# A change to a kernel

A Trainium2 kernel in raw Bass. Each change is traced through the code before it is run; then its result is given, and at the end why.

## The inputs

From the reference program:

~~~python
kernel_name = 'mk_decoder_postln_d1_seqx_r4_6bf86f'
~~~

The reference program's inputs, by name, type and shape:

~~~text
x: float32 [16, 100, 512]
ctx_512: float32 [16, 361, 128]
L0_attn_Wq: float32 [512, 512]
L0_attn_bq: float32 [512]
L0_attn_Wk: float32 [128, 512]
L0_attn_bk: float32 [128]
L0_attn_Wv: float32 [128, 512]
L0_attn_bv: float32 [128]
L0_attn_Wo: float32 [512, 512]
L0_attn_bo: float32 [512]
L0_xattn_Wq: float32 [512, 512]
L0_xattn_Wkv_expand: float32 [1024, 128]
L0_xattn_Wout: float32 [512, 512]
L0_ffn_gate_w: float32 [8, 512]
L0_ffn_expert_w: float32 [8, 512, 512]
L0_ffn_expert_b: float32 [8, 512]
~~~

## The kernel

This version passes the check below. Parts that the changes do not touch are left out, as marked.

~~~python
from contextlib import ExitStack
import concourse.bass as bass
from concourse import mybir
F32 = mybir.dt.float32
F32R = mybir.dt.float32r
U32 = mybir.dt.uint32
ALU = mybir.AluOpType
ACT = mybir.ActivationFunctionType
AX_X = mybir.AxisListType.X
B, T, D, P = 16, 100, 512, 128
KC = D // P
HQ, HKV, HD = 32, 8, 16
J = HQ // HKV
XH, XD = 16, 32
XC = 4
KVW = HKV * HD
QKW = D + KVW
QKVW = D + 2 * KVW
E = 8
EPS = 1e-5
SELF_SCALE = HD ** -0.5
CROSS_SCALE = XD ** -0.5
VPITCH = P + HD
XRECIPS = 6
GB = 4
NG = B // GB
GT = GB * T
LO = 32
def build_decoder(nc, x, xT, ctxT, w_qkv, b_qkv, w_o, b_o, w_xkv, w_xq, w_xo, w_gate, w_exp, b_exp,
                  rope_cos, rope_sin, ident_c, select_c, causal_c, causal_t_c, expert_ids_c, out):
    with ExitStack() as ctx:
        def sb(name, shape, dt=F32, stack=ctx):
# ... lines 33 to 37 left out
        const_ready = sem("const_ready")
# ... lines 39 to 53 left out
        roped_cos = sem("roped_cos")
# ... lines 55 to 93 left out
        xqt_high = sem("xqt_high")
        xqt_split = sem("xqt_split")
# ... lines 96 to 102 left out
        stx_done = sem("stx_done")
        expx_done = sem("expx_done")
        pvx_done = sem("pvx_done")
        xrecip_done = sem("xrecip_done")
# ... lines 107 to 154 left out
        banks = ctx.enter_context(nc.psum_tensor("banks", [P, 8, 512], F32))
        PJ = [banks[:, 0, :], banks[:, 1, :]]
        PT = [banks[:, 2, :], banks[:, 3, :]]
        PU = [banks[:, 4, :], banks[:, 5, :]]
        PO = [banks[:, 6, :], banks[:, 7, :]]
        TB = [banks[:, i, :] for i in (2, 3, 0, 1)]
# ... lines 161 to 180 left out
        ident_r = sb("ident_r", [P, P], F32R)
        minus_half = sb("minus_half", [T, 1])
        eps_col = sb("eps_col", [T, 1])
        def three_passes(out, a_hi, a_lo, b_hi, b_lo, first=True, last=True):
            nc.tensor.matmul(out, a_hi, b_hi, start=first, stop=False)
            nc.tensor.matmul(out, a_hi, b_lo, start=False, stop=False)
            return nc.tensor.matmul(out, a_lo, b_hi, start=False, stop=last)
        with ExitStack() as attn:
            def asb(name, shape, dt=F32):
                return sb(name, shape, dt, attn)
            weights = [("qkv", w_qkv, KC, QKVW), ("o", w_o, KC, D), ("xkv", w_xkv, 1, 2 * D),
                       ("xq", w_xq, KC, D), ("xo", w_xo, KC, D)]
# ... lines 193 to 195 left out
            landing, at = {}, 0
            for n, _, kc, m in weights:
                if at + kc * m > B * D:
                    at = 0
                landing[n] = w_landing[:, at:at + kc * m].rearrange("p (c m) -> p c m", c=kc)
# ... lines 201 to 212 stand in the diff
            xT_hi = asb("xT_hi", [P, KC, T], F32R)
            xT_lo = asb("xT_lo", [P, KC, T], F32R)
            qk = asb("qk", [T, QKW])
            rot_c = asb("rot_c", [T, QKW])
            rot_s = asb("rot_s", [T, QKW])
            q_parts = asb("q_parts", [T, HQ, 2, HD], F32R)
            k_parts = asb("k_parts", [T, 2, HKV, 2, HD], F32R)
            qT = asb("qT", [P, 2, J, T], F32R)
            kT = asb("kT", [P, 2, 2, 4, T], F32R)
            v_wide = asb("v_wide", [T, 2, 4, VPITCH])
# ... lines 223 to 229 stand in the diff
            norms = asb("norms", [T, 2, 10])
            (stats, moments, var_eps, rstd), (ystats, ymoments, yvar_eps, yrstd) = (
                (norms[:, n, 0:6], norms[:, n, 6:8], norms[:, n, 8:9], norms[:, n, 9:10]) for n in range(2))
            x1 = asb("x1", [T, D])
# ... lines 234 to 237 left out
            x1T_hi = asb("x1T_hi", [P, KC, T], F32R)
            x1T_lo = asb("x1T_lo", [P, KC, T], F32R)
            xq_tok = asb("xq_tok", [T, D])
            xk_oT = asb("xk_oT", [P, D])
# ... lines 242 to 253 stand in the diff
            summed_y = rot_c[:, 0:D]
            oxT_hi = asb("oxT_hi", [P, KC, T], F32R)
            oxT_lo = asb("oxT_lo", [P, KC, T], F32R)
            def chunked(src):
# ... lines 258 to 266 left out
            with nc.Block() as block:
                @block.sync
                def _(sp):
# ... lines 270 to 284 left out
                    for dst, src in ((ident, ident_c), (bias_qkv, b_qkv), (cos_t, rope_cos), (sin_t, rope_sin),
                                     (bias_o, b_o), (select_in, select_c), (causal_in, causal_c), (causal_t_in, causal_t_c)):
# ... lines 287 to 292 left out
                    load_weight("xo", w_xo)
                    def step(it, self_, cross, outp, more):
# ... lines 295 to 300 left out
                def _(act):
                    def copy(dst, src):
                        return nc.scalar.activation(dst, src, ACT.Copy)
                    def split_weight(n):
                        act.wait_ge(w_loaded[n], 16)
                        copy(w_hi[n][:], landing[n]).then_inc(w_high, 1)
                    def split_x(b):
                        act.wait_ge(xT_loaded, 16 * b + 16)
                        act.wait_ge(kv_done, b)
                        copy(xT_hi[:], xT_in[:]).then_inc(x_high, 1)
                    def copy_kT(b):
                        act.wait_ge(kt_done, b + 1)
                        for strip in range(4):
                            rows = slice(32 * strip, 32 * strip + 32)
                            copy(kT[rows, :, :, strip, :], PO[0][rows, 0:4 * T].rearrange("p (s h t) -> p s h t", s=2, h=2))\
                                .then_inc(kt_read, 1)
                    def high_qk(b):
                        act.wait_ge(roped, b + 1)
                        copy(q_parts[:, :, 0, :], qk[:, 0:D].rearrange("t (h d) -> t h d", d=HD))\
                            .then_inc(q_high, 1)
                        for dup in range(2):
                            copy(k_parts[:, 0, :, dup, :], qk[:, D:QKW].rearrange("t (h d) -> t h d", d=HD))\
                                .then_inc(k_high, 1)
                    split_x(0)
                    split_weight("qkv")
                    act.wait_ge(const_loaded, 16 * 8)
                    copy(ident_r[:], ident[:]).then_inc(const_ready, 1)
                    copy(select[:], select_in[:]).then_inc(const_ready, 1)
# ... lines 329 to 335 stand in the diff
                        if self_:
                            for n in range(2):
                                act.wait_ge(qt_done, 2 * b + n + 1)
                                copy(qT[:, n], PJ[n][:, 0:4 * T]).then_inc(qt_read, 1)
                        if cross:
                            act.wait_ge(x1t_done, c + 1)
                            copy(x1T_hi[:], PO[1][:, 0:KC * T]).then_inc(x1t_high, 1)
                            act.wait_ge(xk_done, c + 1)
                            copy(xk_tok[:], PU[1][0:T, :]).then_inc(xk_copied, 1)
                            act.wait_ge(xv_done, c + 1)
                            copy(xv_wide[:, :, 0:XD], PJ[1][0:T, :].rearrange("t (h d) -> t h d", d=XD))\
                                .then_inc(xv_copied, 1)
                        if self_:
                            act.wait_ge(ctx_loaded, 16 * b + 16)
                            copy(cT_hi[:], cT_in[:]).then_inc(c_high, 1)
                        if more:
                            split_x(b + 1)
                        if cross:
                            act.wait_ge(xq_done, c + 1)
                            copy(xq_tok[:], PJ[0][0:T, :]).then_inc(xq_copied, 1)
                        if outp:
                            act.wait_ge(cross_norm, 4 * y + 4)
# ... lines 358 to 364 stand in the diff
                            act.wait_ge(mt_done, b + 1)
                            copy(maxT[:], PO[1][:, 0:J * T]).then_inc(mt_read, 1)
                        for u in range(HKV):
                            if self_:
# ... lines 369 to 371 left out
                                elif outp:
                                    act.wait_ge(pvx_done, 4 * it - 7 + u)
                                nc.scalar.activation(probs[:, u % 4], PU[u % 2][0:T, 0:J * T], ACT.Exp,
                                                     scale=SELF_SCALE).then_inc(exp_done, 1)
                            if u == 4 and cross:
                                if outp:
                                    act.wait_ge(yres_added, c)
                                copy(x1_old[:], x1[:]).then_inc(x1_kept, 1)
                        if cross:
                            act.wait_ge(mxt_done, c + 1)
                            copy(xmaxT[:], PJ[1][:, 0:XC * T]).then_inc(mxt_read, 1)
# ... lines 383 to 387 left out
                        for i in range(XC):
# ... lines 389 to 392 left out
                            if i == 1 and self_:
                                act.wait_ge(self_norm, 2 * b + 2)
                                copy(oT_hi[:], oT[:]).then_inc(ot_high, 1)
                            if cross:
                                act.wait_ge(stx_done, 4 * c + i + 1)
                                if self_:
                                    act.wait_ge(pv_done, 8 * b + 4 + i + 1)
                                else:
                                    act.wait_ge(pvx_done, 4 * c + i - 3)
                                nc.scalar.activation(probs[:, i], PU[i % 2][0:T, 0:XC * T], ACT.Exp,
                                                     scale=CROSS_SCALE).then_inc(expx_done, 1)
                    pipeline(act, step)
                @block.gpsimd
                def _(pool):
                    def split_x(b):
                        pool.wait_ge(x_high, b + 1)
# ... lines 409 to 415 stand in the diff
                    nc.gpsimd.memset(xv_wide[:], 1.0).then_inc(const_ready, 1)
                    nc.gpsimd.memset(kT[:].bitcast(F32), 0.0).then_inc(const_ready, 1)
                    nc.gpsimd.memset(minus_half[:], -0.5).then_inc(const_ready, 1)
                    nc.gpsimd.memset(eps_col[:], EPS).then_inc(const_ready, 1)
                    def rotate(b, cross_before, outp_before):
                        pool.wait_ge(k_ready, b + 1)
                        if cross_before:
# ... lines 423 to 429 stand in the diff
                                                    qk[:, D:QKW].rearrange("t (h d) -> t h d", d=HD),
                                                    k_parts[:, 0, :, dup, :].bitcast(F32), ALU.subtract)\
# ... lines 432 to 438 stand in the diff
                        if self_:
                            pool.wait_ge(xin_loaded, 16 * b + 16)
                            pool.wait_ge(res_added, b)
                            nc.gpsimd.tensor_tensor(xres[:], xin[:], bias_o[:], ALU.add).then_inc(xres_ready, 1)
# ... lines 443 to 468 left out
                def _(dve):
                    v = nc.vector
                    def low_part(dst, src, hi):
                        return v.tensor_tensor(dst, src, hi.bitcast(F32), ALU.subtract)
                    def split_weight(n):
# ... lines 474 to 480 stand in the diff
                        v.tensor_tensor(qk[:, 0:D], PJ[0][0:T, :], bias_qkv[:, 0:D], ALU.add)\
                            .then_inc(q_ready, 1)
                        dve.wait_ge(kv_done, b + 1)
                        v.tensor_tensor(qk[:, D:QKW], PJ[1][0:T, 0:KVW], bias_qkv[:, D:QKW], ALU.add)\
                            .then_inc(k_ready, 1)
                        v.tensor_tensor(v_wide[:, :, :, 0:HD],
                                        PJ[1][0:T, KVW:2 * KVW].rearrange("t (a h d) -> t a h d", a=2, d=HD),
                                        bias_qkv[:, QKW:QKVW].rearrange("t (a h d) -> t a h d", a=2, d=HD),
                                        ALU.add).then_inc(kv_ready, 1)
                        dve.wait_ge(q_ready, b + 1)
# ... lines 491 to 500 stand in the diff
                        v.tensor_tensor(qk[:], rot_c[:], rot_s[:], ALU.add).then_inc(roped, 1)
                    def low_q(b):
                        dve.wait_ge(q_high, b + 1)
                        low_part(q_parts[:, :, 1, :], qk[:, 0:D].rearrange("t (h d) -> t h d", d=HD),
                                 q_parts[:, :, 0, :]).then_inc(q_split, 1)
                    def cross_reciprocals(half, first, last):
                        cols = slice(first * T, last * T)
                        v.reciprocal(xrecip[:, cols], PT[half][:, cols]).then_inc(xrecip_done, 1)
                    def cross_normalise(i):
                        at = 64 * (i % 2)
                        v.tensor_tensor(oxT[XD * i:XD * i + XD, :], PT[i // 2][at:at + XD, 0:XC * T],
                                        xrecip[at + XD:at + 2 * XD, :], ALU.mult).then_inc(cross_norm, 1)
                    rotate(0, False)
                    low_q(0)
                    def step(it, self_, cross, outp, more):
                        b, c, y = it, it - 1, it - 2
                        if outp:
                            dve.wait_ge(pvx_done, 4 * y + 4)
                            dve.wait_ge(cross_norm, 4 * y + 2)
                            cross_reciprocals(1, 0, 2)
                        for g in range(HKV):
                            if g == 0 and cross:
                                dve.wait_ge(x1t_high, c + 1)
                                low_part(x1T_lo[:], PO[1][:, 0:KC * T].rearrange("p (c t) -> p c t", c=KC), x1T_hi[:])\
                                    .then_inc(x1t_split, 1)
                            if self_:
                                dve.wait_ge(s_done, 8 * b + g + 1)
                                col = 32 * (g % 4) + g // 4
                                v.reduce_max(row_max[:, :, col], PU[g % 2][0:T, 0:J * T].rearrange("q (j k) -> q j k", j=J),
                                             AX_X).then_inc(s_max, 1)
                            if g < 2 and outp:
                                cross_reciprocals(1, g + 2, g + 3)
                            if g == 2 and outp:
                                dve.wait_ge(xrecip_done, XRECIPS * y + XRECIPS)
                                cross_normalise(2)
# ... lines 536 to 544 stand in the diff
                        if outp:
                            dve.wait_ge(wxo_done, y + 1)
                            dve.wait_ge(x1_kept, y + 1)
# ... lines 548 to 561 stand in the diff
                                v.tensor_scalar(x2[:, y, :], summed_y[:], ymoments[:, 0:1], yrstd[:], ALU.subtract, ALU.mult)\
                                    .then_inc(x2_ready, 1)
                        if self_:
                            for half in range(2):
                                dve.wait_ge(pv_done, 8 * b + 4 * half + 4)
# ... lines 567 to 571 left out
                                v.tensor_tensor(oT[64 * half:64 * half + 64, :], PO[half][0:P // 2, 0:J * T], recip[:],
                                                ALU.mult).then_inc(self_norm, 1)
# ... lines 574 to 578 left out
                        if self_:
                            dve.wait_ge(ot_high, b + 1)
                            low_part(oT_lo[:], oT[:].rearrange("p (c t) -> p c t", c=KC), oT_hi[:]).then_inc(ot_split, 1)
                        if more:
                            rotate(b + 1, cross)
                        if cross:
                            dve.wait_ge(pvx_done, 4 * c + 2)
                            if self_:
                                dve.wait_ge(self_norm, 2 * b + 2)
                            cross_reciprocals(0, 0, 1)
                        if more:
                            low_q(b + 1)
                        if cross:
                            cross_reciprocals(0, 1, 3)
                        if self_:
                            dve.wait_ge(wo_done, b + 1)
                            dve.wait_ge(xres_ready, b + 1)
                            if more:
                                dve.wait_ge(roped, b + 2)
# ... lines 598 to 604 stand in the diff
                            cross_reciprocals(0, 3, 4)
                        if self_:
                            dve.wait_ge(rstd_done, b + 1)
                            if cross:
                                dve.wait_ge(x1_kept, b)
                            v.tensor_scalar(x1[:], summed[:], moments[:, 0:1], rstd[:], ALU.subtract, ALU.mult)\
                                .then_inc(x1_ready, 1)
                        if cross:
                            if outp:
                                dve.wait_ge(oxt_split, c)
                            dve.wait_ge(xrecip_done, XRECIPS * c + 3)
                            cross_normalise(0)
                            cross_normalise(1)
                    pipeline(dve, step)
                @block.tensor
                def _(pe):
                    mm = nc.tensor.matmul
                    def transposed(bank, tok):
                        for k in range(KC):
                            last = nc.tensor.transpose(bank[:, k * T:(k + 1) * T], tok[:, k * P:(k + 1) * P], ident[0:T, 0:T])
                        return last
                    def project_chunk(out, a_hi, a_lo, n, k, cols=slice(0, D)):
                        return three_passes(out, a_hi[:, k, :], a_lo[:, k, :], w_hi[n][:, k, cols], w_lo[n][:, k, cols],
                                            k == 0, k == KC - 1)
                    def project_qkv(k):
                        last_q = project_chunk(PJ[0][0:T, :], xT_hi, xT_lo, "qkv", k)
                        last_kv = project_chunk(PJ[1][0:T, 0:2 * KVW], xT_hi, xT_lo, "qkv", k, slice(D, QKVW))
                        if k == KC - 1:
                            last_q.then_inc(q_done, 1)
                            last_kv.then_inc(kv_done, 1)
                    def transpose_k(b):
                        pe.wait_ge(k_split, 2 * b + 2)
                        parts = k_parts[:].rearrange("t s h u d -> t (s h u d)")
                        for m in range(4):
# ... lines 639 to 645 stand in the diff
                    for k in range(KC):
                        project_qkv(k)
                    transpose_k(0)
                    def step(it, self_, cross, outp, more):
                        b, c, y = it, it - 1, it - 2
                        if self_:
# ... lines 652 to 654 left out
                            for n in range(2):
                                for m in range(4):
                                    last = mm(PJ[n][:, m * T:(m + 1) * T], parts[:, (4 * n + m) * P:(4 * n + m + 1) * P],
                                              ident_r[0:T, 0:T], start=True, stop=True)
                                last.then_inc(qt_done, 1)
                        if cross:
# ... lines 661 to 665 left out
                            three_passes(PU[1][0:T, :], cT_hi[:], cT_lo[:], w_hi["xkv"][:, 0, 0:D], w_lo["xkv"][:, 0, 0:D])\
                                .then_inc(xk_done, 1)
                        for g in range(HKV):
                            if g == 1 and cross:
                                if self_:
                                    pe.wait_ge(qt_read, 2 * b + 2)
                                three_passes(PJ[1][0:T, :], cT_hi[:], cT_lo[:], w_hi["xkv"][:, 0, D:2 * D],
# ... lines 673 to 675 left out
                            if self_:
# ... lines 677 to 680 left out
                                if g == 1 and cross:
# ... lines 682 to 684 left out
                                for j in range(J):
                                    last = mm(PU[g % 2][0:T, j * T:(j + 1) * T], qT[:, gh, j, :], kT[:, 0, gh, g % 4, :],
                                              start=True, stop=True)
                                last.then_inc(s_done, 1)
                            if cross and 1 <= g <= KC:
                                if g == 1:
                                    pe.wait_ge(x1t_split, c + 1)
                                last = project_chunk(PJ[0][0:T, :], x1T_hi, x1T_lo, "xq", g - 1)
                                if g == KC:
                                    last.then_inc(xq_done, 1)
                        if cross:
                            pe.wait_ge(xv_copied, c + 1)
                            pe.wait_ge(xq_copied, c + 1)
                            transposed(PJ[1], xq_tok).then_inc(xqt_done, 1)
                            transposed(PO[0], xk_tok).then_inc(xkt_done, 1)
                        if self_:
                            pe.wait_ge(s_max, 8 * b + 8)
                            for j in range(J):
                                last = mm(PO[1][:, j * T:(j + 1) * T], row_max[:, j, :], ident_r[0:T, 0:T], start=True, stop=True)
                            last.then_inc(mt_done, 1)
                        if outp:
                            if isinstance(it, int) and it == 2:
                                pe.wait_ge(w_ready, w_order["xo"] + 1)
                            pe.wait_ge(oxt_split, y + 1)
                            for k in range(KC):
# ... lines 710 to 721 stand in the diff
                            gh, bank = g // 4, PU[g % 2][0:T, 0:J * T]
                            mm(bank, select[:, g:g + 1].to_broadcast([P, T]), maxT[:], start=True, stop=False)
                            mm(bank, kT[:, 0, gh, g % 4, :], qT[:, gh], start=False, stop=False)
                            mm(bank, kT[:, 1, gh, g % 4, :], qT[:, gh], start=False, stop=True)\
                                .then_inc(st_done, 1)
                        def values(g):
                            pe.wait_ge(exp_done, 8 * b + g + 1)
                            stationary = v_wide[:, g // 4].rearrange("k h n -> k (h n)")[:, (g % 4) * P:(g % 4 + 1) * P]
                            mm(PO[g // 4][:, 0:J * T], stationary, probs[:, g % 4].rearrange("k j q -> k (j q)"),
                               start=(g % 4 == 0), stop=(g % 4 == 3)).then_inc(pv_done, 1)
                        if self_:
# ... lines 733 to 739 stand in the diff
                                scores_t(g)
                            if cross and g <= XC:
                                cross_scores(g - 1)
                            if self_:
# ... lines 744 to 750 stand in the diff
                            values(HKV - 1)
                        if more:
# ... lines 753 to 771 stand in the diff
                        if more:
                            for k in range(KC):
                                project_qkv(k)
                        if cross:
                            if outp:
                                pe.wait_ge(yres_added, y + 1)
                            cross_values(0)
                            cross_scores_t(1)
# ... lines 780 to 785 left out
                        if cross:
                            cross_values(1)
                            cross_scores_t(2)
                        if self_:
                            for k in range(KC // 2, KC):
                                last = project_chunk(PO[1][0:T, :], oT_hi, oT_lo, "o", k)
                            last.then_inc(wo_done, 1)
                        if more:
                            transpose_k(b + 1)
                        if cross:
                            cross_scores_t(3)
                            cross_values(2)
                            cross_values(3)
# ... lines 799 to 826 left out
        with nc.Block() as block:
# ... lines 828 to 846 left out
            def _(act):
                def copy(dst, src):
                    return nc.scalar.activation(dst, src, ACT.Copy)
                def high_expert(e):
                    act.wait_ge(ew_loaded[e], 16)
                    copy(ew_hi[e][:], ew_in[e][:]).then_inc(ew_high, 1)
                def logits_copy(g):
                    act.wait_ge(gate_done, g + 1)
                    copy(logits[:, g * GB:(g + 1) * GB], PT[0][0:T, 0:GB * E].rearrange("t (b e) -> t b e", b=GB))\
# ... lines 856 to 858 left out
                def gates_copy(g):
                    act.wait_ge(gt_done, g + 1)
                    copy(gT_hi[:, g], PT[1][0:E, 0:GT]).then_inc(gt_high, 1)
                for b in range(0, B, 2):
                    act.wait_ge(t2_done, b + 1)
                    copy(x2T[:, b // GB, b % GB], TB[b % 4][:, 0:KC * T]).then_inc(t2_even, 1)
# ... lines 865 to 869 left out
                def group(tg):
                    for e in range(E):
                        act.wait_ge(scaled, tg * E + e + 1)
                        copy(xg_hi[e % 2][:], xg_in[e % 2][:]).then_inc(xg_high, 1)
                        if isinstance(tg, int):
# ... lines 875 to 880 left out
                            if e == 4:
                                act.wait_ge(eb_loaded, 16)
                                copy(eb_hi[0:E], eb_in).then_inc(eb_high, 1)
                                copy(eb_hi[LO:LO + E], eb_in).then_inc(eb_high, 1)
# ... lines 885 to 910 left out
            def _(dve):
                v = nc.vector
                def route(g):
                    at = slice(g * GB, (g + 1) * GB)
# ... lines 915 to 925 left out
                    for r in range(2):
                        v.tensor_tensor(pick[:, r, at], ids[:].unsqueeze(1).to_broadcast([T, GB, E]),
                                        top_atf[:, at, r].unsqueeze(2).to_broadcast([T, GB, E]), ALU.is_equal)\
# ... lines 929 to 934 left out
                    v.tensor_tensor(share[:, 1, at], ex[:, at], share[:, 0, at], ALU.mult).then_inc(top_step, 1)
                    dve.wait_ge(top_step, 8 * g + 6)
                    for r in range(2):
                        v.tensor_tensor(pick[:, r, at], pick[:, r, at], share[:, r, at].unsqueeze(2).to_broadcast([T, GB, E]),
                                        ALU.mult).then_inc(top_step, 1)
                    dve.wait_ge(top_step, 8 * g + 8)
                    v.tensor_tensor(gates[:, at], pick[:, 0, at], pick[:, 1, at], ALU.add).then_inc(gates_ready, 1)
                def low_gates(g):
                    dve.wait_ge(gt_high, g + 1)
                    v.tensor_tensor(gT_lo[:, g], PT[1][0:E, 0:GT], gT_hi[:, g].bitcast(F32), ALU.subtract)\
# ... lines 945 to 951 left out
                def scale(tg, e, fill=False):
# ... lines 953 to 956 left out
                    v.tensor_tensor(xg_in[s][:], x2T[:, tg].rearrange("p b c t -> p c b t"),
                                    PJ[s][:, 0:GT].rearrange("p (b t) -> p b t", b=GB).unsqueeze(1)
                                    .to_broadcast([P, KC, GB, T]), ALU.mult).then_inc(scaled, 1)
# ... lines 960 to 968 left out
                        v.tensor_tensor(sumT[:, oc].rearrange("p (b t) -> p b t", b=GB),
                                        PY[oc][:, 0:GT].rearrange("p (b t) -> p b t", b=GB), x2T[:, tg, :, oc, :], ALU.add)\
                            .then_inc(summed_t, 1)
                def normalise(tg, pair):
# ... lines 973 to 979 stand in the diff
                        dve.wait_ge(fin_rstd, tg * GB + i + 1)
                        dve.wait_ge(fin_free[i], 16 * (tg + 1))
                        v.tensor_scalar(fin[:, i, :], PT[i % 2][0:T, :], fmoments[:, i, 0:1], frstd[:, i:i + 1],
                                        ALU.subtract, ALU.mult).then_inc(fin_ready, 1)
# ... lines 984 to 1004 left out
            def _(pe):
                mm = nc.tensor.matmul
                def gate_logits(g):
                    for b in range(g * GB, (g + 1) * GB):
                        for k in range(KC):
                            last = mm(PT[0][0:T, (b % GB) * E:(b % GB) * E + E], x2T[:, g, b % GB, k, :], gate_in[:, k, :],
                                      start=k == 0, stop=k == KC - 1)
                    last.then_inc(gate_done, 1)
                def transpose_gates(g):
                    pe.wait_ge(gates_ready, g + 1)
                    for i in range(GB):
                        last = nc.tensor.transpose(PT[1][0:E, i * T:(i + 1) * T], gates[:, g * GB + i, :], ident[0:T, 0:T])
                    last.then_inc(gt_done, 1)
                for b in range(B):
# ... lines 1019 to 1023 left out
                    for k in range(KC):
                        last = nc.tensor.transpose(TB[b % 4][:, k * T:(k + 1) * T], x2[:, b, k * P:(k + 1) * P], ident[0:T, 0:T])
                    last.then_inc(t2_done, 1)
# ... lines 1027 to 1032 left out
                def spread_gates(tg, e, fill=False):
                    if not fill:
                        pe.wait_ge(scaled, tg * E + e - 1)
                    mm(PJ[e % 2][:, 0:GT], spread[:, e:e + 1].to_broadcast([P, P]), gT[:, tg], start=True, stop=True)\
                        .then_inc(gb_done, 1)
                def expert(tg, e):
# ... lines 1039 to 1042 left out
                    for oc in range(KC):
                        cols, acc = slice(oc * P, (oc + 1) * P), PY[oc][:, 0:GT]
                        if e == 0 and not first:
                            pe.wait_ge(summed_t, (tg - 1) * KC + oc + 1)
                        if e == E - 1:
                            if first and oc == 0:
                                pe.wait_ge(eb_split, 2)
                            mm(acc, eb_hi[:, cols], gT[:, tg], start=False, stop=False)
                            mm(acc, eb_lo[:, cols], gT[:, tg], start=False, stop=False)
                        for k in range(KC):
                            last = three_passes(acc, ew_hi[e][:, k, cols], ew_lo[e][:, k, cols], xg_hi[e % 2][:, k], xg_lo[e % 2][:, k],
                                                e == 0 and k == 0, e == E - 1 and k == KC - 1)
                        if oc == KC - 1:
                            last.then_inc(xg_used, 1)
                        elif e == E - 1:
                            last.then_inc(y_done, 1)
                def back(tg, pair):
                    for i in (2 * pair, 2 * pair + 1):
# ... lines 1061 to 1064 left out
                        for k in range(KC):
                            last = nc.tensor.transpose(PT[i % 2][0:T, k * P:(k + 1) * P], sumT[:, k, i * T:(i + 1) * T], ident[:])
                        last.then_inc(yt_done, 1)
# ... lines 1068 to 1101 left out
def kernel(x, ctx_512, L0_attn_Wq, L0_attn_bq, L0_attn_Wk, L0_attn_bk, L0_attn_Wv, L0_attn_bv, L0_attn_Wo, L0_attn_bo,
           L0_xattn_Wq, L0_xattn_Wkv_expand, L0_xattn_Wout, L0_ffn_gate_w, L0_ffn_expert_w, L0_ffn_expert_b):
    import numpy as np
    import concourse.bacc as bacc
    from concourse.bass_utils import run_bass_kernel_spmd
    def q_order(w):
        return w.reshape(2, 4, J, HD, -1).transpose(0, 2, 1, 3, 4).reshape(D, -1)
    def x_order(w):
        return w.reshape(4, XC, XD, -1).transpose(1, 0, 2, 3).reshape(D, -1)
    def rows(v):
        return np.broadcast_to(np.asarray(v)[None, :], (T, v.shape[0]))
    x, ctx = np.asarray(x), np.asarray(ctx_512)
    wq, bq = q_order(np.asarray(L0_attn_Wq)), q_order(np.asarray(L0_attn_bq)[:, None])[:, 0]
    wkv = np.asarray(L0_xattn_Wkv_expand)
# ... lines 1116 to 1124 stand in the diff
        "xT": x.reshape(B * T, D).T,
        "ctxT": ctx[:, :T, :].reshape(B * T, P).T,
        "w_qkv": np.concatenate([wq, np.asarray(L0_attn_Wk), np.asarray(L0_attn_Wv)]).T,
        "b_qkv": rows(np.concatenate([bq, np.asarray(L0_attn_bk), np.asarray(L0_attn_bv)])),
        "w_o": np.asarray(L0_attn_Wo).T.reshape(HKV, J, HD, D).transpose(1, 0, 2, 3).reshape(D, D),
# ... lines 1130 to 1145 stand in the diff
    nc = bacc.Bacc("TRN2", target_bir_lowering=False, num_devices=1)
    args = [nc.dram_tensor(k, v.shape, mybir.dt.from_np(v.dtype), kind="ExternalInput").ap() for k, v in arrays.items()]
    args.append(nc.dram_tensor("out", (B, T, D), F32, kind="ExternalOutput").ap())
    build_decoder(nc, *args)
    r = run_bass_kernel_spmd(nc, [arrays], core_ids=[0])
    return r.results[0]["out"]
~~~

## The check

Each version is built for the chip and then run in the instruction-level simulator with its race detector on. The run must end, and the outputs must be finite and agree with the reference within bounds. A version can fail by a data race, a semaphore race, a deadlock, NaN or inf, wrong values, a read of memory that it has not written, or a refusal by the build. The simulator fills memory that was never written with NaN and refuses most reads of bytes that still belong to an earlier tile.

## Change 1, to the kernel above

~~~diff
--- before.py
+++ after.py
@@ -201,12 +201,12 @@
                 at += kc * m
             bias_qkv = asb("bias_qkv", [T, QKVW])
             bias_o = asb("bias_o", [T, D])
-            cos_t = asb("cos_t", [T, QKW])
-            sin_t = asb("sin_t", [T, QKW])
-            causal = asb("causal", [T, XC, T], F32R)
-            causal_t = asb("causal_t", [T, XC, T], F32R)
-            select_in = asb("select_in", [P, HKV])
-            select = asb("select", [P, HKV], F32R)
+            cos_t = asb("cos_t", [T, HD])
+            sin_t = asb("sin_t", [T, HD])
+            causal = asb("causal", [T, T], F32R)
+            causal_t = asb("causal_t", [T, T], F32R)
+            select_in = asb("select_in", [P, HKV + XC])
+            select = asb("select", [P, HKV + XC], F32R)
             xin = asb("xin", [T, D])
             xres = asb("xres", [T, D])
             xT_in = asb("xT_in", [P, KC, T])
@@ -223,7 +223,7 @@
             row_max = asb("row_max", [T, J, P], F32R)
             maxT = asb("maxT", [P, J * T], F32R)
             probs = asb("probs", [T, 4, J, T])
-            causal_in, causal_t_in = probs[:, 0], probs[:, 1]
+            causal_in, causal_t_in = probs[:, 0, 0], probs[:, 1, 0]
             summed = rot_s[:, 0:D]
             oT_hi = asb("oT_hi", [P, KC, T], F32R)
             oT_lo = asb("oT_lo", [P, KC, T], F32R)
@@ -242,12 +242,11 @@
             xk_tok = xk_oT[0:T, :]
             oT = xk_oT[:, 0:J * T]
             xv_wide = asb("xv_wide", [T, XH, 2 * XD])
-            xqT_hi = asb("xqT_hi", [P, XC, T], F32R)
-            xqT_lo = asb("xqT_lo", [P, XC, T], F32R)
+            xqT_hi = asb("xqT_hi", [P, XC, 4, T], F32R)
+            xqT_lo = asb("xqT_lo", [P, XC, 4, T], F32R)
             xkT_hi = asb("xkT_hi", [P, XC, T], F32R)
             xkT_lo = asb("xkT_lo", [P, XC, T], F32R)
-            xrow_max = asb("xrow_max", [T, XC, P], F32R)
-            xmaxT = asb("xmaxT", [P, XC * T], F32R)
+            xrow_max, xmaxT = row_max, maxT
             xrecip = asb("xrecip", [P, XC * T])
             recip = xrecip[0:P // 2, :]
             oxT = asb("oxT", [P, XC * T])
@@ -329,7 +328,7 @@
                     copy(causal[:], causal_in).then_inc(const_ready, 1)
                     copy(causal_t[:], causal_t_in).then_inc(const_ready, 1)
                     high_qk(0)
-                    act.wait_ge(const_ready, 11)
+                    act.wait_ge(const_ready, 12)
                     copy_kT(0)
                     def step(it, self_, cross, outp, more):
                         b, c, y = it, it - 1, it - 2
@@ -358,7 +357,10 @@
                             copy(oxT_hi[:], oxT[:]).then_inc(oxt_high, 1)
                         if cross:
                             act.wait_ge(xqt_done, c + 1)
-                            copy(xqT_hi[:], PJ[1][:, 0:XC * T]).then_inc(xqt_high, 1)
+                            for strip in range(4):
+                                rows = slice(32 * strip, 32 * strip + 32)
+                                copy(xqT_hi[rows, :, strip, :], PJ[1][rows, 0:XC * T].rearrange("p (c t) -> p c t", c=XC))\
+                                    .then_inc(xqt_high, 1)
                             act.wait_ge(xkt_done, c + 1)
                             copy(xkT_hi[:], PO[0][:, 0:XC * T]).then_inc(xkt_high, 1)
                         if self_:
@@ -409,7 +411,8 @@
                         nc.gpsimd.tensor_tensor(xT_lo[:], xT_in[:], xT_hi[:].bitcast(F32), ALU.subtract)\
                             .then_inc(x_split, 1)
                     nc.gpsimd.memset(row_max[:].bitcast(F32), 0.0).then_inc(const_ready, 1)
-                    nc.gpsimd.memset(xrow_max[:].bitcast(F32), 0.0).then_inc(const_ready, 1)
+                    nc.gpsimd.memset(xqT_hi[:].bitcast(F32), 0.0).then_inc(const_ready, 1)
+                    nc.gpsimd.memset(xqT_lo[:].bitcast(F32), 0.0).then_inc(const_ready, 1)
                     nc.gpsimd.memset(v_wide[:], 0.0).then_inc(zeroed, 1)
                     pool.wait_ge(zeroed, 1)
                     nc.gpsimd.memset(v_wide[:, :, :, P // 2:P // 2 + HD], 1.0).then_inc(const_ready, 1)
@@ -423,7 +426,9 @@
                             pool.wait_ge(roped, b)
                         if outp_before:
                             pool.wait_ge(x2_ready, b - 2)
-                        nc.gpsimd.tensor_tensor(rot_c[:], qk[:], cos_t[:], ALU.mult).then_inc(roped_cos, 1)
+                        nc.gpsimd.tensor_tensor(rot_c[:].rearrange("t (h d) -> t h d", d=HD), qk[:].rearrange("t (h d) -> t h d", d=HD),
+                                                cos_t[:].unsqueeze(1).to_broadcast([T, HQ + HKV, HD]), ALU.mult)\
+                            .then_inc(roped_cos, 1)
                         for dup in range(2):
                             pool.wait_ge(k_high, 2 * b + dup + 1)
                             nc.gpsimd.tensor_tensor(k_parts[:, 1, :, dup, :],
@@ -432,7 +437,7 @@
                                 .then_inc(k_split, 1)
                     split_x(0)
                     pool.wait_ge(const_loaded, 16 * 8)
-                    pool.wait_ge(const_ready, 11)
+                    pool.wait_ge(const_ready, 12)
                     rotate(0, False, False)
                     def step(it, self_, cross, outp, more):
                         b, c, y = it, it - 1, it - 2
@@ -474,7 +479,7 @@
                         dve.wait_ge(w_high, w_order[n] + 1)
                         low_part(w_lo[n][:], landing[n], w_hi[n][:]).then_inc(w_ready, 1)
                     split_weight("qkv")
-                    dve.wait_ge(const_ready, 11)
+                    dve.wait_ge(const_ready, 12)
                     dve.wait_ge(const_loaded, 16 * 8)
                     def rotate(b, x1_before):
                         dve.wait_ge(q_done, b + 1)
@@ -491,10 +496,10 @@
                         dve.wait_ge(k_ready, b + 1)
                         if x1_before:
                             dve.wait_ge(x1_ready, b - 1)
-                        halves = [t.rearrange("t (h s d) -> t h s d", s=2, d=HD // 2)
-                                  for t in (rot_s[:], qk[:], sin_t[:])]
+                        halves = [t.rearrange("t (h s d) -> t h s d", s=2, d=HD // 2) for t in (rot_s[:], qk[:])]
                         for s in range(2):
-                            v.tensor_tensor(halves[0][:, :, s], halves[1][:, :, 1 - s], halves[2][:, :, s],
+                            sines = sin_t[:, s * HD // 2:(s + 1) * HD // 2].unsqueeze(1).to_broadcast([T, HQ + HKV, HD // 2])
+                            v.tensor_tensor(halves[0][:, :, s], halves[1][:, :, 1 - s], sines,
                                             ALU.mult).then_inc(roped_sin, 1)
                         dve.wait_ge(roped_sin, 2 * b + 2)
                         dve.wait_ge(roped_cos, b + 1)
@@ -536,9 +541,11 @@
                             if g == 3 and outp:
                                 cross_normalise(3)
                         if cross:
-                            dve.wait_ge(xqt_high, c + 1)
-                            low_part(xqT_lo[:], PJ[1][:, 0:XC * T].rearrange("p (c t) -> p c t", c=XC), xqT_hi[:])\
-                                .then_inc(xqt_split, 1)
+                            for strip in range(4):
+                                rows = slice(32 * strip, 32 * strip + 32)
+                                dve.wait_ge(xqt_high, 4 * c + strip + 1)
+                                low_part(xqT_lo[rows, :, strip, :], PJ[1][rows, 0:XC * T].rearrange("p (c t) -> p c t", c=XC),
+                                         xqT_hi[rows, :, strip, :]).then_inc(xqt_split, 1)
                             dve.wait_ge(xkt_high, c + 1)
                             low_part(xkT_lo[:], PO[0][:, 0:XC * T].rearrange("p (c t) -> p c t", c=XC), xkT_hi[:])\
                                 .then_inc(xkt_split, 1)
@@ -548,14 +555,14 @@
                             v.tensor_tensor(summed_y[:], PT[0][0:T, :], x1_old[:], ALU.add).then_inc(yres_added, 1)
                             dve.wait_ge(yres_added, y + 1)
                             v.bn_stats(ystats[:], summed_y[:]).then_inc(ystats_done, 1)
-                            dve.wait_ge(const_ready, 11)
+                            dve.wait_ge(const_ready, 12)
                             dve.wait_ge(ystats_done, y + 1)
                             v.bn_aggr(ymoments[:], ystats[:]).then_inc(ymom_done, 1)
                         for i in range(XC):
                             if cross:
                                 dve.wait_ge(sx_done, 4 * c + i + 1)
                                 bank = (PJ[0], PT[1])[i % 2]
-                                v.reduce_max(xrow_max[:, :, 32 * i], bank[0:T, 0:XC * T].rearrange("q (c k) -> q c k", c=XC),
+                                v.reduce_max(xrow_max[:, i].rearrange("q (h r) -> q h r", h=XC)[:, :, 2], bank[0:T, 0:XC * T].rearrange("q (c k) -> q c k", c=XC),
                                              AX_X).then_inc(sx_max, 1)
                             if i == 1 and outp:
                                 dve.wait_ge(yrstd_done, y + 1)
@@ -598,7 +605,7 @@
                             v.tensor_tensor(summed[:], PO[1][0:T, :], xres[:], ALU.add).then_inc(res_added, 1)
                             dve.wait_ge(res_added, b + 1)
                             v.bn_stats(stats[:], summed[:]).then_inc(stats_done, 1)
-                            dve.wait_ge(const_ready, 11)
+                            dve.wait_ge(const_ready, 12)
                             dve.wait_ge(stats_done, b + 1)
                             v.bn_aggr(moments[:], stats[:]).then_inc(mom_done, 1)
                         if cross:
@@ -639,7 +646,7 @@
                             last = mm(PO[0][:, m * T:(m + 1) * T], parts[:, m * P:(m + 1) * P], ident_r[0:T, 0:T],
                                       start=True, stop=True)
                         last.then_inc(kt_done, 1)
-                    pe.wait_ge(const_ready, 11)
+                    pe.wait_ge(const_ready, 12)
                     pe.wait_ge(const_loaded, 16 * 8)
                     pe.wait_ge(w_ready, w_order["qkv"] + 1)
                     pe.wait_ge(x_split, 1)
@@ -710,12 +717,13 @@
                                 last = project_chunk(PT[0][0:T, :], oxT_hi, oxT_lo, "xo", k)
                             last.then_inc(wxo_done, 1)
                         def cross_scores(i):
-                            rows, bank = slice(32 * i, 32 * i + 32), (PJ[0], PT[1])[i % 2]
+                            bank = (PJ[0], PT[1])[i % 2]
                             if i >= 2:
                                 pe.wait_ge(sx_max, 4 * c + i - 1)
-                            mm(bank[0:T, 0:XC * T], ident_r[0:T, 0:T], causal[:], start=True, stop=False)
+                            mm(bank[0:T, 0:XC * T].rearrange("q (h k) -> q h k", h=XC), ident_r[0:T, 0:T],
+                               causal[:].unsqueeze(1).to_broadcast([T, XC, T]), start=True, stop=False)
                             for h in range(XC):
-                                last = mm(bank[0:T, h * T:(h + 1) * T], xqT_hi[rows, h, :], xkT_hi[rows, h, :],
+                                last = mm(bank[0:T, h * T:(h + 1) * T], xqT_hi[:, h, i, :], xkT_hi[:, h, :],
                                           start=False, stop=h == XC - 1)
                             last.then_inc(sx_done, 1)
                         def scores_t(g):
@@ -733,7 +741,7 @@
                             pe.wait_ge(mt_read, b + 1)
                             scores_t(0)
                         if cross:
-                            pe.wait_ge(xqt_split, c + 1)
+                            pe.wait_ge(xqt_split, 4 * c + 4)
                             pe.wait_ge(xkt_split, c + 1)
                         for g in range(1, HKV):
                             if self_:
@@ -744,7 +752,7 @@
                                 values(g - 1)
                         if cross:
                             pe.wait_ge(sx_max, 4 * c + 4)
-                            for h in range(XC):
+                            for h in range(4):
                                 last = mm(PJ[1][:, h * T:(h + 1) * T], xrow_max[:, h, :], ident_r[0:T, 0:T], start=True, stop=True)
                             last.then_inc(mxt_done, 1)
                         if self_:
@@ -753,19 +761,18 @@
                             pe.wait_ge(x_split, b + 2)
                         if cross:
                             pe.wait_ge(mxt_read, c + 1)
-                        def cross_scores_t(i):
-                            rows, bank = slice(32 * i, 32 * i + 32), PU[i % 2][0:T]
-                            mm(bank[:, 0:XC * T], ident_r[0:T, 0:T], causal_t[:], start=True, stop=False)
-                            mm(bank[:, 0:XC * T], select[:, i:i + 1].to_broadcast([P, T]), xmaxT[:], start=False, stop=False)
-                            for h in range(XC):
-                                last = three_passes(bank[:, h * T:(h + 1) * T], xkT_hi[rows, h, :], xkT_lo[rows, h, :],
-                                                    xqT_hi[rows, h, :], xqT_lo[rows, h, :], False, h == XC - 1)
-                            last.then_inc(stx_done, 1)
-                        def cross_values(i):
-                            pe.wait_ge(expx_done, 4 * c + i + 1)
-                            for h in range(XC):
-                                last = mm(PT[i // 2][64 * (i % 2):64 * (i % 2) + 64, h * T:(h + 1) * T],
-                                          xv_wide[:, XC * i + h, :], probs[:, i, h, :], start=True, stop=True)
+                        def cross_scores_t(n):
+                            bank = PU[n % 2][0:T, 0:XC * T].rearrange("k (s q) -> k s q", s=4)
+                            mm(bank, ident_r[0:T, 0:T], causal_t[:].unsqueeze(1).to_broadcast([T, XC, T]), start=True, stop=False)
+                            bank = PU[n % 2][0:T, 0:XC * T]
+                            mm(bank, select[:, HKV + n:HKV + n + 1].to_broadcast([P, T]), xmaxT[:], start=False, stop=False)
+                            three_passes(bank, xkT_hi[:, n, :], xkT_lo[:, n, :], xqT_hi[:, n], xqT_lo[:, n], False, True)\
+                                .then_inc(stx_done, 1)
+                        def cross_values(n):
+                            pe.wait_ge(expx_done, 4 * c + n + 1)
+                            for i in range(4):
+                                last = mm(PT[n // 2][64 * (n % 2):64 * (n % 2) + 64, i * T:(i + 1) * T],
+                                          xv_wide[:, XC * i + n, :], probs[:, n, i, :], start=True, stop=True)
                             last.then_inc(pvx_done, 1)
                         if cross:
                             cross_scores_t(0)
@@ -973,7 +980,7 @@
                     for i in (2 * pair, 2 * pair + 1):
                         dve.wait_ge(yt_done, tg * GB + i + 1)
                         v.bn_stats(fstats[:, i, :], PT[i % 2][0:T, :]).then_inc(fin_stats, 1)
-                        dve.wait_ge(const_ready, 11)
+                        dve.wait_ge(const_ready, 12)
                         dve.wait_ge(fin_stats, tg * GB + i + 1)
                         v.bn_aggr(fmoments[:, i, :], fstats[:, i, :]).then_inc(fin_mom, 1)
                     for i in (2 * pair, 2 * pair + 1):
@@ -1116,9 +1123,11 @@
     inv_freq = (1.0 / 10000.0 ** (np.arange(0, HD, 2, dtype=np.float32) / HD)).astype(np.float32)
     ang = np.arange(T, dtype=np.float32)[:, None] * inv_freq[None, :]
     cos, sin = np.cos(ang), np.sin(ang)
-    select = np.zeros((P, HKV), np.float32)
+    select = np.zeros((P, HKV + XC), np.float32)
     for g in range(HKV):
         select[32 * (g % 4) + g // 4, g] = -1.0
+    for n in range(XC):
+        select[32 * n + 2, HKV + n] = -1.0
     causal = np.where(np.arange(T)[None, :] <= np.arange(T)[:, None], 0.0, -1e30).astype(np.float32)
     arrays = {
         "x": x,
@@ -1130,16 +1139,16 @@
         "b_o": rows(L0_attn_bo),
         "w_xkv": np.concatenate([x_order(wkv[:D]), wkv[D:]]).T,
         "w_xq": x_order(np.asarray(L0_xattn_Wq)).T,
-        "w_xo": x_order(np.asarray(L0_xattn_Wout).T),
+        "w_xo": np.asarray(L0_xattn_Wout).T,
         "w_gate": np.asarray(L0_ffn_gate_w).T,
         "w_exp": np.asarray(L0_ffn_expert_w),
         "b_exp": np.asarray(L0_ffn_expert_b),
-        "rope_cos": np.tile(np.concatenate([cos, cos], 1), (1, QKW // HD)),
-        "rope_sin": np.tile(np.concatenate([-sin, sin], 1), (1, QKW // HD)),
+        "rope_cos": np.concatenate([cos, cos], 1),
+        "rope_sin": np.concatenate([-sin, sin], 1),
         "ident": np.eye(P, dtype=np.float32),
         "select": select,
-        "causal": np.broadcast_to(causal[:, None, :], (T, XC, T)),
-        "causal_t": np.broadcast_to(causal.T[:, None, :], (T, XC, T)),
+        "causal": causal,
+        "causal_t": causal.T,
         "expert_ids": np.broadcast_to(np.arange(E, dtype=np.float32)[None, :], (T, E)),
     }
     arrays = {f"in_{k}": np.ascontiguousarray(v) for k, v in arrays.items()}
~~~

### Trace

**1. Hunks.**
- `cos_t`, `sin_t` become [T, 16]; `causal`, `causal_t` [T, T]; `select_in`, `select` [P, 12]; `causal_in`, `causal_t_in` are [T, T] views of `probs`.
- `xqT_hi`, `xqT_lo` become [P, 4, 4, T]; `xrow_max`, `xmaxT` become names for `row_max`, `maxT`.
- ACT: `xqt_high` rises four times a step, reading PJ[1] by strips.
- Pool: memsets of `xqT_hi` and `xqT_lo` replace the `xrow_max` memset; cosine product with a broadcast table.
- `const_ready` waits go from 11 to 12 everywhere.
- DVE: sine product with broadcast; `xqt_split` by strips; cross maxima at column 32h+2.
- PE: `cross_scores`, `cross_scores_t`, `cross_values` re-indexed; the `xqt_split` wait becomes 4c+4.
- Host: select rows 32n+2; `w_xo` in natural order; small tables.

**2. Counting `const_ready`.** ACT adds ident_r, select, causal, causal_t: 4. Pool adds row_max, xqT_hi, xqT_lo, v_wide ones, xv_wide, kT, minus_half, eps_col: 8. The sum is 12. ACT makes its four increments before `high_qk(0)`, and Pool's eight stand before its own wait, so the DVE wait that leads to `roped` can be met. All printed waits ask for the full total, so which engine comes first does not matter.

**3. RoPE.** HQ+HKV = 40 and 40·16 = 640 = QKW. For s=0 the sine slice is 0:8, holding -sin, and multiplies the second half of each head; s=1 takes 8:16, +sin, with the first half. Operand shapes are [T,40,8] on both inputs and the output. The cosine product is [T,40,16] on all three, SBUF only, legal for Pool. The values equal those of the tiled tables.

**4. Head numbering.** `x_order` reshapes to (4, XC, XD) and swaps: head 4a+b sits in chunk b, strip a. ACT writes `xqT_hi[rows, :, strip, :]` from strip `strip`, so slot (chunk c, strip s) holds head 4s+c on rows 32s..32s+31. The other rows must be zero: the Pool memsets cover all 128 partitions, ACT reaches `act.wait_ge(const_ready, 12)` before its first strip copy, DVE likewise for the low part, and later copies touch the same rows only. `cross_scores(i)` multiplies `xqT_hi[:, h, i, :]` by `xkT_hi[:, h, :]`: the zero rows remove other heads, leaving 4i+h. `xkT` is written on all 128 rows, so no zero meets NaN.

**5. Maxima.** For i=0, `xrow_max[:, 0]` viewed [q,4,32] at `[:, :, 2]` receives columns 2, 34, 66, 98 = heads 0,1,2,3. For i=3 they are heads 12..15 in row 3. The transposes give `maxT[p, s*T+q] = row_max[q, s, p]`, so partition 32n+2, block s is head 4s+n. `select[32n+2, 8+n] = -1` picks it. `cross_scores_t(n)` yields block s = Σ over all rows of `xkT[:, n]` and `xqT[:, n, s]` = head 4s+n. These match. Self columns are 32(g%4)+{0,1}, never column 2, and contents elsewhere are zeros or finite maxima, so the zero entries of select add 0.

**6. Values and output.** `cross_values(n)` pairs `xv_wide[:, 4i+n]` with `probs[:, n, i]`, head 4i+n. `cross_normalise(n)` puts it in rows 32n, block i: feature 128i+32n = 32(4i+n), natural order. `w_xo` is now plain `Wout.T`; consistent.

**7. Can shared `row_max` race?** The self transpose on PE reads all columns, column 2 included. DVE's cross write waits on `sx_done` 4c+i+1, raised by matmuls issued after that transpose; the Trainium skill's TensorE page states that matmuls complete in program order. The cross transpose reads columns 0 and 1; DVE's next self write waits on `s_done` of the next step, later on PE. Reads after writes are covered by `s_max` 8b+8 and `sx_max` 4c+4. At it=1 (b=1, c=0): 8 self maxima, which bring `s_max` to 16, then 4 cross ones; at it=16 only cross runs, over old finite self columns.

**8. Can shared `maxT` race?** `scores_t(0..7)` finish before the `xrow_max` transposes on PE, and ACT's copy into `xmaxT` waits on `mxt_done` c+1. `cross_scores_t(0..3)` precede the next `mt_done`. PE's reads wait on `mt_read` b+1 and `mxt_read` c+1. Both directions are ordered.

**9. Strip semaphores.** c=0: DVE waits 1,2,3,4; c=7: 29..32; c=15: 61..64. ACT alone increments. PE waits 4c+4 on `xqt_split`: 4, 32, 64, the count DVE reaches. Overwriting `xqT_hi` waits for `xqt_done` c+1, which PE raises after the previous step's `cross_scores_t(3)`; DVE's low write follows it through `xqt_high`.

**10. PSUM: does DVE reading strip 0 of PJ[1] meet ACT reading strip 1?** They may overlap in time in one bank. The strips are partitions 0-31 and 32-63, different quadrants. The Trainium skill's PSUM page reports this measured clean and gives the collision unit as bank × quadrant. DVE cannot read ACT's current quadrant because strip s needs 4c+s+1. PJ[1] is next written by the max transposes, after PE has waited for `xqt_split`. The low part has one PSUM input and one SBUF input, in legal form.

**11. Matmul groups.** Each mask product starts over 400 columns (1600 B, one bank), shape [T,4,T] on moving and output; all later products use start=False on those columns, so they accumulate. The mask moving operand repeats with step 0 on a free dim, partitions still from dim 0. `xqT_hi[:, n]` against a flat 400-column output has the same form as `qT[:, gh]`. Stationary operands are at most 128 columns.

**12. Constants.** DMA destinations `probs[:, 0, 0]` and `probs[:, 1, 0]` are [T,T], as are the DRAM arrays; select is [P,12] on both sides. `causal[q,k]` through the identity gives the [q,k] mask; `causal.T` gives [k,q].

**13. Space.** Freed: 4992 + 2400 + 2048 + 1600 = 11040 B. Added: 9600 + 32 = 9632 B. Net 1408 B less per partition.

**14. Weighing.** No value, count or order fault came out. Riskiest is step 10's concurrent bank read, closed by `dve.wait_ge(xqt_high, 4 * c + strip + 1)` with the quadrant rule; next is the shared `row_max`, closed by `dve.wait_ge(sx_done, 4 * c + i + 1)`. Left-out lines could hold another wait on `xqt_high` or `xqt_split`; none is printed. The forecast is that the version passes.

Verdict before the run: it passes the check (chance of passing: 86 in 100).

### Result

The version passed the check.

## Why change 1 passed

A near version failed with a data race:

~~~text
PsumBankConflict: PSUM bank conflict (core 0): PE WRITE(banks) and the earlier DVE READ(banks) both use PSUM bank 2, partitions 0-31, and nothing orders them: the earlier instruction is DVE instruction #66 and engine PE is only synchronized with DVE instructions through #65.
Prior Instruction I-890 : DVE Reciprocal wait:S[self_norm]>=4 out=[dt.float32@xrecip_set:[[400, 128], [1, 200]]] in=[dt.float32@banks_set+1024:[[4096, 128], [1, 200]]]  update:S[xrecip_done]++1
[cut]
~~~

From that version to this one:

~~~diff
--- before.py
+++ after.py
@@ -22,5 +22,5 @@
 CROSS_SCALE = XD ** -0.5
 VPITCH = P + HD
-XRECIPS = 5
+XRECIPS = 6
 GB = 4
 NG = B // GB
@@ -593,7 +593,9 @@
                             if self_:
                                 dve.wait_ge(self_norm, 2 * b + 2)
-                            cross_reciprocals(0, 0, 2)
+                            cross_reciprocals(0, 0, 1)
                         if more:
                             low_q(b + 1)
+                        if cross:
+                            cross_reciprocals(0, 1, 3)
                         if self_:
                             dve.wait_ge(wo_done, b + 1)
@@ -607,4 +609,6 @@
                             dve.wait_ge(stats_done, b + 1)
                             v.bn_aggr(moments[:], stats[:]).then_inc(mom_done, 1)
+                        if cross:
+                            cross_reciprocals(0, 3, 4)
                         if self_:
                             dve.wait_ge(rstd_done, b + 1)
@@ -616,7 +620,5 @@
                             if outp:
                                 dve.wait_ge(oxt_split, c)
-                            dve.wait_ge(pvx_done, 4 * c + 4)
-                            cross_reciprocals(0, 2, 4)
-                            dve.wait_ge(xrecip_done, XRECIPS * c + 2)
+                            dve.wait_ge(xrecip_done, XRECIPS * c + 3)
                             cross_normalise(0)
                             cross_normalise(1)
@@ -770,5 +772,5 @@
                             pe.wait_ge(expx_done, 4 * c + n + 1)
                             for i in range(4):
-                                last = mm(PT[i // 2][64 * (i % 2):64 * (i % 2) + 64, n * T:(n + 1) * T],
+                                last = mm(PT[n // 2][64 * (n % 2):64 * (n % 2) + 64, i * T:(i + 1) * T],
                                           xv_wide[:, XC * i + n, :], probs[:, n, i, :], start=True, stop=True)
                             last.then_inc(pvx_done, 1)
@@ -1138,5 +1140,5 @@
         "w_xkv": np.concatenate([x_order(wkv[:D]), wkv[D:]]).T,
         "w_xq": x_order(np.asarray(L0_xattn_Wq)).T,
-        "w_xo": x_order(np.asarray(L0_xattn_Wout).T),
+        "w_xo": np.asarray(L0_xattn_Wout).T,
         "w_gate": np.asarray(L0_ffn_gate_w).T,
         "w_exp": np.asarray(L0_ffn_expert_w),
~~~

The riskiest place is where PE's `cross_values` and DVE's `cross_reciprocals` share the PT banks. DVE waits only for `pvx_done` 4c+2 before it reads `PT[0]` (bank 2), and PE goes on to `cross_values(2)` and `cross_values(3)` with no wait on those reads. The line that keeps this safe is `PT[n // 2][64 * (n % 2):64 * (n % 2) + 64, i * T:(i + 1) * T]`. Trips n=0 and 1 fill bank 2, and trips 2 and 3 write bank 3.

The near version used `PT[i // 2]` with columns `n * T`, so every n wrote both banks. Its message fits: the Reciprocal waits on `self_norm` >= 4 (b=1, c=0) and reads 200 columns at element 1024, which is bank 2, columns 0 to 199. That is `cross_reciprocals(0, 0, 2)`. PE's write is likely `cross_values(2)`, in columns 200 to 299. The columns differ, but the bank and partitions 0-31 are the same.

The deciding rule is in both the message and the Trainium skill's PSUM page: two engines need ordering per bank × quadrant, whatever the columns. What `cross_values(2)` and `cross_values(3)` write to bank 3 is read only in the next step, after `dve.wait_ge(pvx_done, 4 * y + 4)`. DVE's earlier `reduce_max` reads of `PT[1]` in the same step are covered by `pe.wait_ge(sx_max, 4 * c + 4)`.

On a chip. No chip run of this version is shown, and a pass in the simulator leaves that open.

The trace in hindsight. The forecast was right. Recounted: 4 + 8 = 12 increments of `const_ready`; strip waits 29..32 at c=7 and 61..64 at c=15; a net 1408 B freed. Steps 4 to 6 decided the values, and steps 7 to 10 closed the shared buffers and PJ[1]. The gap is in step 6: it placed `cross_values(n)` by row and block for correctness only, and never asked whether PE's n=2 and n=3 writes could meet DVE's reciprocals on `PT[0]`, the place where the near version raced. The result settles, for the simulator, the doubt in step 14 about left-out waits on `xqt_high` or `xqt_split`.

To carry over. When a change swaps the loop index that picks a PSUM bank, list which banks each trip writes, and compare them with what another engine reads after a partial-count wait such as `pvx_done` 4c+2. Disjoint columns of one bank and quadrant do not count as separate.
